# A change to a kernel

A Trainium2 kernel in Tile for eight cores. Each change is traced through the code before it is run; then its result is given, and at the end why.

## The inputs

From the reference program:

~~~python
kernel_name = 'mk_conv_attn_hybrid_d2_conv_nchw256_r2_dcbaa4'
~~~

The reference program's inputs, by name, type and shape, before any split over the cores:

~~~text
x: bfloat16 [4, 128, 32, 32]
L0_conv_Wq: bfloat16 [16, 128]
L0_conv_bq: bfloat16 [16]
L0_conv_Wk: bfloat16 [16, 128]
L0_conv_bk: bfloat16 [16]
L0_conv_Wv: bfloat16 [128, 128]
L0_conv_bv: bfloat16 [128]
L0_conv_gamma: bfloat16 [1]
L1_attn_qkv_w: bfloat16 [128, 2048]
L1_attn_qkv_b: bfloat16 [2048]
L1_attn_lunchbox: bfloat16 [128, 32]
L1_attn_proj_w: bfloat16 [1024, 128]
L1_attn_proj_b: bfloat16 [128]
L1_ffn_router_w: bfloat16 [8, 128]
L1_ffn_w1: bfloat16 [8, 341, 128]
L1_ffn_w2: bfloat16 [8, 128, 341]
L1_ffn_w3: bfloat16 [8, 341, 128]
~~~

## The kernel

This version passes the check below.

~~~python
import concourse.bass as bass
import concourse.tile as tile
from concourse import mybir
from concourse.masks import make_identity
from concourse.replica_groups import get_cc_xor_peer_info
BF = mybir.dt.bfloat16
F32 = mybir.dt.float32
AF = mybir.ActivationFunctionType
OP = mybir.AluOpType
AX = mybir.AxisListType
ET = mybir.EngineType
NE = 8
NH = 341
OFF = (0, 128, 213)
CUT = (0, 256, 384, 512)
OUT = ((0,), (1, 2))
def input_shard_spec():
    return {"x": (("core_a", "core_b"), None, None, None)}
def _popcount(info):
    return bin(info.peer_dma_mask).count("1")
def kernel(tc, ins, outs):
    nc = tc.nc
    out = outs[0][:, :, :, :]
    ins = {k: a[tuple(slice(None) for _ in a.shape)] for k, a in ins.items()}
    with (
        tc.sbuf_pool(name="const", bufs=1) as cp,
        tc.sbuf_pool(name="work", bufs=4) as wp,
        tc.manual_schedule(),
    ):
        _body(tc, nc, ins, out, cp, wp)
def _body(tc, nc, ins, out, cp, wp):
    def sb(name, shape, dt=BF):
        return cp.tile(shape, dt, name=name)
    def route(arm, to_rank):
        return get_cc_xor_peer_info(arm.logical, (arm.logical % 8) ^ to_rank, node_id_4=arm.node_id_4)
    def flat(a):
        return a.rearrange("p a b -> p (a b)")
    ps1 = tc.psum_pool(name="ps1", bufs=1)
    pp = ps1.__enter__()
    S = [pp.tile([128, 2, 512], F32, name=f"S{k}") for k in range(3)]
    K = [pp.tile([128, 512], F32, name=f"K{k}") for k in range(2)]
    KB = [k[:].bitcast(BF) for k in K]
    SB = [flat(k[:]).bitcast(BF) for k in S]
    xs = sb("xs", [128, 2, 512])
    ident = sb("ident", [128, 128])
    perm = sb("perm", [128, 128])
    wqk = sb("wqk", [16, 2, 128])
    bqc = sb("bqc", [16, 1])
    wv = sb("wv", [128, 128])
    gam = sb("gam", [128, 1])
    bvr = sb("bvr", [1, 128])
    pbr = sb("pbr", [1, 128])
    pbb = sb("pbb", [128, 128])
    tpb = sb("tpb", [128, 2, 128], F32)
    qkvw = sb("qkvw", [128, 2, 512])
    brow = sb("brow", [8, 128])
    lb = sb("lb", [128, 32])
    pw = sb("pw", [128, 8, 128])
    rw = sb("rw", [8, 128])
    w1t = sb("w1t", [128, 2656])
    w3t = sb("w3t", [128, 2656])
    wtl = sb("wtl", [128, 2, 128])
    wtt = sb("wtt", [128, 2, 128])
    w2t = sb("w2t", [128, 3, 1024])
    ones = sb("ones", [1, 128])
    junk = sb("junk", [128, 512])
    eps5 = sb("eps5", [128, 1], F32)
    permf = sb("permf", [128, 128], F32)
    xin = ins["x"][0].rearrange("c h w -> c (h w)")
    nc.sync.dma_start(out=wqk[:, 1, :], in_=ins["L0_conv_Wk"])
    for arm in tc.SwitchCoreId([ET.SP], n=128):
        s = arm.logical % 2
        nc.sync.dma_start(out=xs[:, 0, :], in_=xin[:, 512 * s:512 * (s + 1)])
        nc.sync.dma_start(out=xs[:, 1, :], in_=xin[:, 512 * (1 - s):512 * (2 - s)])
    nc.sync.dma_start(out=wv[:], in_=ins["L0_conv_Wv"])
    nc.scalar.dma_start(out=wqk[:, 0, :], in_=ins["L0_conv_Wq"])
    nc.scalar.preload_act_table_set("natural_log_exp_and_others")
    nc.scalar.dma_start(out=rw[:], in_=ins["L1_ffn_router_w"])
    nc.scalar.dma_start(out=lb[:], in_=ins["L1_attn_lunchbox"])
    nc.vector.memset(junk[:], 0.0)
    nc.vector.memset(ones[:], 1.0)
    nc.vector.memset(eps5[:], 1e-5)
    lno = [sb(f"lno{k}", [128, 258]) for k in range(2)]
    for k in range(2):
        nc.vector.memset(lno[k][:, 256:258], 0.0)
    make_identity(nc, ident[:])
    nc.gpsimd.dma_start(out=bqc[:], in_=ins["L0_conv_bq"].unsqueeze(1))
    nc.gpsimd.dma_start(out=gam[:], in_=ins["L0_conv_gamma"].unsqueeze(0).to_broadcast([128, 1]))
    nc.gpsimd.dma_start(out=bvr[:], in_=ins["L0_conv_bv"].unsqueeze(0))
    nc.gpsimd.dma_start(out=pbr[:], in_=ins["L1_attn_proj_b"].unsqueeze(0))
    for arm in tc.SwitchCoreId([ET.Pool], n=128):
        s = arm.logical % 2
        for qv in range(2):
            lo = 1024 * qv + 512 * s
            nc.gpsimd.dma_start(out=qkvw[:, qv, :], in_=ins["L1_attn_qkv_w"][:, lo:lo + 512])
            nc.gpsimd.dma_start(
                out=brow[4 * qv:4 * qv + 4, :],
                in_=ins["L1_attn_qkv_b"][lo:lo + 512].rearrange("(h d) -> h d", h=4),
            )
        for hf in range(2):
            nc.gpsimd.tensor_copy(
                out=perm[:, 64 * hf:64 * hf + 64], in_=ident[:, 64 * (hf ^ s):64 * (hf ^ s) + 64]
            )
    nc.gpsimd.tensor_copy(out=permf[:], in_=perm[:])
    w1f = ins["L1_ffn_w1"].rearrange("e h c -> (e h) c")
    w3f = ins["L1_ffn_w3"].rearrange("e h c -> (e h) c")
    w2f = ins["L1_ffn_w2"].rearrange("e c h -> (e c) h")
    for j in range(3):
        nc.sync.dma_start_transpose(out=w2t[:, j, :], in_=w2f[:, OFF[j]:OFF[j] + 128])
    nc.sync.dma_start_transpose(out=w1t[:], in_=w1f[0:2656, :])
    nc.sync.dma_start_transpose(out=w3t[:], in_=w3f[0:2656, :])
    nc.sync.dma_start(out=pw[:], in_=ins["L1_attn_proj_w"].rearrange("(j d) c -> d j c", j=8))
    nc.sync.dma_start(out=wtl[:, 0, :], in_=w1f[2600:2728, :])
    nc.sync.dma_start(out=wtl[:, 1, :], in_=w3f[2600:2728, :])
    nc.sync.dma_start(out=pbb[:], in_=ins["L1_attn_proj_b"].unsqueeze(0).to_broadcast([128, 128]))
    lnp = [sb(f"lnp{k}", [128, 258]) for k in range(2)]
    NP = len(CUT) - 1
    ya = [sb(f"ya{g}", [128, 8, CUT[o[-1] + 1] - CUT[o[0]]]) for g, o in enumerate(OUT)]
    yo = [sb(f"yo{g}", [128, CUT[o[-1] + 1] - CUT[o[0]]]) for g, o in enumerate(OUT)]
    ccx = tc.collective(
        replica_groups=[list(range(8))], shared_outs=[lnp[0][:], lnp[1][:]] + [y[:] for y in ya], sems=2 + NP
    )
    cc = ccx.__enter__()
    def warm(n, ps, cols=128):
        for _ in range(n):
            nc.tensor.matmul(ps[:, 0:cols], junk[:, 0:128], junk[:, 0:cols], start=True, stop=True)
    a_sb = sb("a_sb", [128, 128])
    b_sb = sb("b_sb", [128, 1], F32)
    u = sb("u", [128, 512])
    wvt = sb("wvt", [128, 128])
    vt = sb("vt", [128, 8, 128])
    gamf = sb("gamf", [128, 1], F32)
    xres = sb("xres", [128, 512])
    warm(5, S[1][:, 1, :], 512)
    warm(1, S[1][:, 1, :])
    nc.tensor.matmul(S[2][:, 0, 0:128], wqk[:, 0, :], wqk[:, 1, :], start=True, stop=True)
    nc.tensor.matmul(S[2][:, 0, 128:129], wqk[:, 1, :], bqc[:], start=True, stop=True)
    nc.vector.tensor_scalar(out=a_sb[:], in0=S[2][:, 0, 0:128], scalar1=0.25, scalar2=None, op0=OP.mult)
    nc.vector.tensor_scalar(out=b_sb[:], in0=S[2][:, 0, 128:129], scalar1=0.25, scalar2=None, op0=OP.mult)
    warm(4, S[1][:, 1, :])
    nc.tensor.matmul(S[1][:, 0, 0:128], a_sb[:], xs[:, 0, 0:128], start=True, stop=True)
    nc.tensor.matmul(S[2][:, 0, 0:384], a_sb[:], xs[:, 0, 128:512], start=True, stop=True)
    nc.tensor.transpose(KB[1][:, 0:128], wv[:], ident[:])
    nc.vector.tensor_scalar(out=u[:, 0:128], in0=S[1][:, 0, 0:128], scalar1=b_sb[:], scalar2=None, op0=OP.add)
    nc.scalar.activation(out=u[:, 128:512], in_=S[2][:, 0, 0:384], func=AF.Identity, bias=b_sb[:])
    nc.vector.tensor_copy(out=wvt[:], in_=KB[1][:, 0:128])
    nc.vector.tensor_copy(out=gamf[:], in_=gam[:])
    rs = sb("rs", [128, 4], F32)
    nmax = sb("nmax", [128, 4], F32)
    rr = sb("rr", [128, 4], F32)
    t = sb("t", [128, 4, 128], F32)
    lnt = sb("lnt", [128, 4, 128])
    mv = sb("mv", [128, 4, 2], F32)
    st = sb("st", [128, 4, 6], F32)
    lv = sb("lv", [128, 4], F32)
    rstd = sb("rstd", [128, 4], F32)
    mv2 = sb("mv2", [128, 4, 2], F32)
    st2 = sb("st2", [128, 4, 6], F32)
    lv2 = sb("lv2", [128, 4], F32)
    rstd2 = sb("rstd2", [128, 4], F32)
    p = [sb(f"p{i}", [128, 1024]) for i in range(4)]
    pt = [sb(f"pt{i}", [128, 8, 128]) for i in range(4)]
    nmr = sb("nmr", [128, 4], F32)
    def scores(i):
        for b in range(2):
            nc.tensor.matmul(S[i % 3][:, b, :], u[:, 128 * i:128 * i + 128], xs[:, b, :], start=True, stop=True)
    def rowmax(i):
        nc.vector.tensor_reduce(
            out=nmax[:, i:i + 1], in_=flat(S[i % 3][:]), axis=AX.X, op=OP.max, negate=True
        )
    def expo(i):
        nc.scalar.activation(
            out=p[i][:], in_=flat(S[i % 3][:]), func=AF.Exp, bias=nmax[:, i:i + 1], accum_out=rs[:, i:i + 1]
        )
    def values(half):
        nc.tensor.matmul(
            K[1 - half][:], ones[:], bvr[:].unsqueeze(1).to_broadcast([1, 4, 128]), start=True, stop=False,
            skip_group_check=True,
        )
        for m in range(4):
            nc.tensor.matmul(
                K[1 - half][:, 128 * m:128 * m + 128], xs[:, half, 128 * m:128 * m + 128], wvt[:], start=False,
                stop=m == 3, skip_group_check=True,
            )
    def values_out(half):
        nc.scalar.activation(
            out=flat(vt[:, 4 * half:4 * half + 4, :]), in_=K[1 - half][:], func=AF.Copy, scale=gamf[:]
        )
    def ptrans(i, m0, m1, ps):
        for m in range(m0, m1):
            nc.tensor.transpose(ps[:, 128 * (m - m0):128 * (m - m0) + 128], p[i][:, 128 * m:128 * m + 128], ident[:])
    def pcopy(i, m0, m1, ps, eng):
        eng(out=flat(pt[i][:, m0:m1, :]), in_=ps[:, 0:128 * (m1 - m0)])
    def o_slot(i):
        return K[i % 2][:, 0:128]
    def attend(i):
        for m in range(8):
            nc.tensor.matmul(o_slot(i), pt[i][:, m, :], vt[:, m, :], start=m == 0, stop=m == 7)
    def recip(i):
        nc.vector.reciprocal(out=rr[:, i:i + 1], in_=rs[:, i:i + 1])
    def t_out(i):
        nc.vector.scalar_tensor_tensor(
            out=t[:, i, :], in0=o_slot(i), scalar=rr[:, i:i + 1], in1=xres[:, 128 * i:128 * i + 128],
            op0=OP.mult, op1=OP.add,
        )
    def bn(src, i, st, mv):
        nc.vector.bn_stats(out=st[:, i, :], in_=src[:, i, :])
    def ag(i, st, mv):
        nc.vector.bn_aggr(out=mv[:, i, :], in_=st[:, i, :])
    def root(i, mv, lv, rstd, n=1):
        j = i + n
        nc.scalar.activation(out=lv[:, i:j], in_=mv[:, i:j, 1], func=AF.Ln, bias=eps5[:])
        nc.scalar.activation(out=rstd[:, i:j], in_=lv[:, i:j], func=AF.Exp, scale=-0.5)
    def norm(dst, src, i, mv, rstd):
        nc.vector.tensor_scalar(
            out=dst[:, i, :], in0=src[:, i, :], scalar1=mv[:, i, 0:1], scalar2=rstd[:, i:i + 1],
            op0=OP.subtract, op1=OP.mult,
        )
    def norm_act(dst, src, i, mv, rstd):
        nc.scalar.activation(
            out=dst[:, i, :], in_=src[:, i, :], func=AF.Identity, scale=rstd[:, i:i + 1], bias=nmr[:, i:i + 1]
        )
    def shift(i, mv, rstd, n=1):
        nc.vector.scalar_tensor_tensor(
            out=nmr[:, i:i + n], in0=mv[:, i:i + n, 0], scalar=-1.0, in1=rstd[:, i:i + n], op0=OP.mult, op1=OP.mult
        )
    def lntrans(k):
        for q in range(2):
            nc.tensor.transpose(BB[2 * k][:, 128 * q:128 * q + 128], lnt[:, 2 * k + q, :], ident[:])
    def lnout(k):
        with nc.allow_low_precision(reason="the sum is an operand of a bf16 matmul"):
            nc.scalar.activation(
                out=lno[k][:, 0:256], in_=BB[2 * k][:, 0:256], func=AF.Copy, accum_out=lno[k][:, 256:257]
            )
    scores(0)
    values(0)
    scores(1)
    values(1)
    scores(2)
    rowmax(0)
    values_out(0)
    expo(0)
    rowmax(1)
    values_out(1)
    expo(1)
    scores(3)
    rowmax(2)
    ptrans(0, 0, 8, KB[1])
    for i in range(4):
        nc.tensor.transpose(KB[0][:, 128 * i:128 * i + 128], xs[:, 0, 128 * i:128 * i + 128], ident[:])
    expo(2)
    rowmax(3)
    expo(3)
    nc.vector.tensor_copy(out=xres[:], in_=KB[0][:, 0:512])
    ptrans(1, 0, 8, SB[1])
    pcopy(0, 0, 8, KB[1], nc.vector.tensor_copy)
    pcopy(1, 0, 8, SB[1], nc.vector.tensor_copy)
    ptrans(2, 0, 4, SB[2])
    ptrans(2, 4, 8, SB[2][:, 1024:2048])
    attend(0)
    pcopy(2, 0, 4, SB[2], nc.vector.tensor_copy)
    pcopy(2, 4, 8, SB[2][:, 1024:2048], nc.scalar.copy)
    nc.vector.reciprocal(out=rr[:], in_=rs[:])
    t_out(0)
    attend(1)
    ptrans(3, 0, 4, SB[0])
    ptrans(3, 4, 8, SB[1])
    pcopy(3, 0, 4, SB[0], nc.scalar.copy)
    bn(t, 0, st, mv)
    t_out(1)
    pcopy(3, 4, 8, SB[1], nc.vector.tensor_copy)
    attend(2)
    attend(3)
    bn(t, 1, st, mv)
    ag(0, st, mv)
    t_out(2)
    ag(1, st, mv)
    root(0, mv, lv, rstd, 2)
    bn(t, 2, st, mv)
    t_out(3)
    ag(2, st, mv)
    root(2, mv, lv, rstd)
    bn(t, 3, st, mv)
    ag(3, st, mv)
    norm(lnt, t, 0, mv, rstd)
    norm(lnt, t, 1, mv, rstd)
    root(3, mv, lv, rstd)
    norm(lnt, t, 2, mv, rstd)
    norm(lnt, t, 3, mv, rstd)
    ps1.__exit__(None, None, None)
    ps2 = tc.psum_pool(name="ps2", bufs=1, reuse_waits="tile")
    pq = ps2.__enter__()
    B = [pq.tile([128, 512], F32, name=f"B{k}") for k in range(8)]
    BB = [k[:].bitcast(BF) for k in B]
    nc.tensor.matmul(B[4][:, 0:8], brow[:], ident[0:8, 0:8], start=True, stop=True)
    nc.tensor.matmul(B[4][:, 8:16], rw[:], ident[0:8, 0:8], start=True, stop=True)
    def m_slot(h):
        return B[(6, 7, 4, 5)[h]][:, 0:128]
    def mix_start(h):
        if h < 2:
            nc.tensor.matmul(m_slot(h), ones[:], pbr[:], start=True, stop=False)
            nc.tensor.matmul(m_slot(h), permf[:], t[:, h, :], start=False, stop=False)
        else:
            nc.tensor.matmul(m_slot(h), permf[:], tpb[:, h - 2, :], start=True, stop=False)
    mix_start(0)
    mix_start(1)
    for j in range(8):
        nc.tensor.matmul(B[4][:, 128:256], ident[:], pw[:, j, :], start=j == 0, stop=j == 7)
    lntrans(0)
    lnout(0)
    if True:
        def send():
            for arm in tc.SwitchCoreId([ET.Pool], n=128):
                r = route(arm, (arm.logical % 8) ^ 1)
                for k in range(2):
                    cc.remote_dma(
                        lnp[k][:], lno[k][:], remote_sem=cc.sems[k], pid=r.peer_pid,
                        routing_id=r.peer_routing_id, dma_engine_mask=r.peer_dma_mask,
                    )
        def receive(k):
            for arm in tc.SwitchCoreId([ET.Pool], n=128):
                r = route(arm, (arm.logical % 8) ^ 1)
                cc.wait_inc(cc.sems[k], _popcount(r), acquire=[lnp[k][:]])
        v = sb("v", [128, 4, 2, 2, 256])
        rwt = sb("rwt", [128, 8])
        bvh = sb("bvh", [128, 4], F32)
        lsum = sb("lsum", [128, 1], F32)
        lsc = sb("lsc", [128, 1], F32)
        bql = sb("bql", [128, 4], F32)
        g = sb("g", [128, 4], F32)
        bvg = sb("bvg", [128, 4])
        pws = sb("pws", [128, 128])
        def vbank(sl, k, b):
            return B[((1, 3), (0, 2), (1, 3), (0, 2))[2 * sl + k][b]]
        def vproj(sl, k, heads=range(4)):
            src = (lno, lnp)[sl][k]
            for h in heads:
                nc.tensor.matmul(
                    vbank(sl, k, h // 2)[:, 256 * (h % 2):256 * (h % 2) + 256], qkvw[:, 1, 128 * h:128 * h + 128],
                    src[:, 0:256], start=True, stop=True,
                )
        def vout(sl, k, b, eng):
            eng(
                out=v[:, 2 * b:2 * b + 2, sl, k, :],
                in_=vbank(sl, k, b)[:, 0:512].rearrange("p (h n) -> p h n", h=2),
            )
        def qproj(sl, k):
            for h in range(4):
                nc.tensor.matmul(
                    B[5][:, h:h + 1], qkvw[:, 0, 128 * h:128 * h + 128], (lno, lnp)[sl][k][:, 256:257],
                    start=sl + k + h == 0, stop=sl + k == 2, skip_group_check=True,
                )
        lntrans(1)
        lnout(1)
        for w in range(2):
            nc.tensor.transpose(BB[4][:, 512 + 128 * w:640 + 128 * w], wtl[:, w, :], ident[:])
        send()
        for i in range(2):
            nc.gpsimd.tensor_tensor(out=tpb[:, i, :], in0=t[:, 2 + i, :], in1=pbb[:], op=OP.add)
        vproj(0, 0)
        qproj(0, 0)
        vout(0, 0, 0, nc.scalar.copy)
        nc.vector.tensor_reduce(out=lsum[:], in_=lb[:], axis=AX.X, op=OP.add)
        nc.vector.tensor_copy(out=bvh[:], in_=B[4][:, 4:8])
        nc.vector.tensor_scalar(out=lsc[:], in0=lsum[:], scalar1=128.0 ** -0.5, scalar2=None, op0=OP.mult)
        nc.vector.tensor_copy(out=rwt[:], in_=B[4][:, 8:16])
        nc.vector.tensor_scalar(
            out=bql[:], in0=B[4][:, 0:4], scalar1=lsc[:], scalar2=1024.0, op0=OP.mult, op1=OP.mult
        )
        nc.vector.tensor_copy(out=pws[:], in_=B[4][:, 128:256])
        nc.vector.tensor_copy(out=flat(wtt[:]), in_=BB[4][:, 512:768])
        vout(0, 0, 1, nc.vector.tensor_copy)
        vproj(0, 1)
        qproj(0, 1)
        vout(0, 1, 0, nc.scalar.copy)
        vout(0, 1, 1, nc.vector.tensor_copy)
        receive(0)
        qproj(1, 0)
        vproj(1, 0, (0, 1))
        vout(1, 0, 0, nc.scalar.copy)
        receive(1)
        qproj(1, 1)
        vproj(1, 1, (0, 1))
        vproj(1, 0, (2, 3))
        vproj(1, 1, (2, 3))
        mix_start(2)
        nc.vector.scalar_tensor_tensor(
            out=g[:], in0=B[5][:, 0:4], scalar=lsc[:], in1=bql[:], op0=OP.mult, op1=OP.add
        )
        pg = [sb(f"pg{h}", [128, 8, 128]) for h in range(4)]
        def scale_proj(h, j0=0, j1=8):
            nc.vector.tensor_scalar(
                out=pg[h][:, j0:j1, :], in0=pw[:, j0:j1, :], scalar1=g[:, h:h + 1], scalar2=None, op0=OP.mult
            )
        nc.gpsimd.tensor_tensor(
            out=flat(pg[3][:]), in0=flat(pw[:]), in1=g[:, 3:4].to_broadcast([128, 1024]), op=OP.mult
        )
        nc.gpsimd.memset(w2t[0:43, 2, :], 0.0)
        scale_proj(0, 0, 4)
        scale_proj(0, 4, 8)
        nc.vector.tensor_tensor(out=bvg[:], in0=bvh[:], in1=g[:], op=OP.mult)
        vout(1, 1, 0, nc.scalar.copy)
        vout(1, 0, 1, nc.scalar.copy)
        scale_proj(1)
        scale_proj(2)
        vout(1, 1, 1, nc.scalar.copy)
        t2b = sb("t2b", [128, 4, 128])
        xn = sb("xn", [128, 4, 128])
        xt = sb("xt", [128, 2, 2, 256])
        def mix(h):
            vh = v[:, h].rearrange("d a b (p j) -> d (a b p) j", j=8)
            for j in range(8):
                nc.tensor.matmul(m_slot(h), vh[:, :, j], pg[h][:, j, :], start=False, stop=False)
            nc.tensor.matmul(
                m_slot(h), bvg[:, h:h + 1].to_broadcast([128, 128]), pws[:], start=False, stop=True
            )
        def stats(h):
            nc.vector.bn_stats(out=st2[:, h, :], in_=m_slot(h))
        def norm2(h):
            nc.vector.tensor_scalar(
                out=xn[:, h, :], in0=m_slot(h), scalar1=mv2[:, h, 0:1], scalar2=rstd2[:, h:h + 1],
                op0=OP.subtract, op1=OP.mult,
            )
        def plain(h):
            nc.scalar.copy(out=t2b[:, h, :], in_=m_slot(h))
        xp = (BB[0], BB[2])
        def xtrans(h):
            for kind, m in ((0, ident), (1, perm)):
                lo = 256 * kind + 128 * (h % 2)
                nc.tensor.transpose(xp[h // 2][:, lo:lo + 128], xn[:, h, :], m[:])
        mix_start(3)
        for h in range(4):
            mix(h)
        stats(0)
        ag(0, st2, mv2)
        root(0, mv2, lv2, rstd2)
        plain(0)
        stats(1)
        ag(1, st2, mv2)
        root(1, mv2, lv2, rstd2)
        plain(1)
        stats(2)
        norm2(0)
        ag(2, st2, mv2)
        root(2, mv2, lv2, rstd2)
        stats(3)
        ag(3, st2, mv2)
        root(3, mv2, lv2, rstd2)
        norm2(1)
        xtrans(0)
        warm(2, B[1], 512)
        norm2(2)
        xtrans(1)
        warm(1, B[1], 512)
        norm2(3)
        nc.scalar.preload_act_table_set("silu_and_others")
        plain(2)
        for kind in range(2):
            nc.vector.tensor_copy(out=xt[:, 0, kind, :], in_=xp[0][:, 256 * kind:256 * kind + 256])
        xtrans(2)
        xtrans(3)
        for kind in range(2):
            nc.vector.tensor_copy(out=xt[:, 1, kind, :], in_=xp[1][:, 256 * kind:256 * kind + 256])
        nc.vector.tensor_copy(out=t2b[:, 3, :], in_=m_slot(3))
        lg = B[3][:, 0:32].rearrange("p (i e) -> p i e", i=4)
        sg = sb("sg", [128, 24, 512])
        hh = sb("hh", [128, 24, 512])
        xe = [sb(f"xe{e}", [128, 512]) for e in range(NE)]
        def wchunk(wt, tail, c):
            e, j = divmod(c, 3)
            if e == NE - 1 and j == 2:
                return wtt[:, tail, :]
            return wt[:, e * NH + OFF[j]:e * NH + OFF[j] + 128]
        def up1_bank(c):
            return B[(0, 1, 2, 7, 3, 4, 0, 1, 2, 7, 3, 4)[c] if c < 12 else (2, 4)[c % 2]]
        def up1_half(c, k):
            nc.tensor.matmul(
                up1_bank(c)[:, 256 * k:256 * k + 256], wchunk(w1t, 0, c), xt[:, k, 1, :], start=True, stop=True
            )
        def up1(c, mm=True, act=True):
            b = up1_bank(c)
            if mm:
                nc.tensor.matmul(b[:, :], wchunk(w1t, 0, c), xt[:, :, 1, :], start=True, stop=True)
            if act:
                nc.scalar.activation(out=sg[:, c, :], in_=b[:, :], func=AF.Silu)
        HP = (4, 9, 14, 18)
        def up3(c):
            b = B[(5, 0, 1)[c % 3]]
            nc.tensor.matmul(b[:, :], wchunk(w3t, 1, c), xe[c // 3][:], start=True, stop=True)
            if c in HP:
                h3 = wp.tile([128, 512], BF, name="h3")
                nc.scalar.copy(out=h3[:, :], in_=b[:, :])
                nc.gpsimd.tensor_tensor(out=hh[:, c, :], in0=sg[:, c, :], in1=h3[:, :], op=OP.mult)
            else:
                nc.vector.tensor_tensor(out=hh[:, c, :], in0=sg[:, c, :], in1=b[:, :], op=OP.mult)
        def y_ps(a):
            return B[(7, 3, 6)[a]][:, 0:CUT[a + 1] - CUT[a]]
        def residual(a):
            n = CUT[a + 1] - CUT[a]
            for q in range(n // 128):
                nc.tensor.matmul(
                    y_ps(a)[:, 128 * q:128 * q + 128], t2b[:, CUT[a] // 128 + q, :], perm[:], start=q == 0,
                    stop=False, skip_group_check=True,
                )
        def down(c, a):
            e, j = divmod(c, 3)
            nc.tensor.matmul(
                y_ps(a), w2t[:, j, 128 * e:128 * e + 128], hh[:, c, CUT[a]:CUT[a + 1]],
                start=False, stop=c == 23, skip_group_check=True,
            )
        for k in range(2):
            for i in (2 * k, 2 * k + 1):
                nc.tensor.matmul(
                    lg[:, i, :], xt[:, k, 0, 128 * (i % 2):128 * (i % 2) + 128], rwt[:], start=True, stop=True
                )
            for c in range(2):
                up1_half(c, k)
        up1(0, mm=False)
        m8 = sb("m8", [128, 4, 8], F32)
        for i in range(4):
            nc.vector.max(out=m8[:, i, :], in_=lg[:, i, :])
        ld = sb("ld", [128, 4, 8], F32)
        nc.vector.tensor_tensor(out=ld[:], in0=lg, in1=m8[:, :, 0:1].to_broadcast([128, 4, 8]), op=OP.subtract)
        sel = sb("sel", [128, 4, 8], F32)
        nc.vector.tensor_tensor(out=sel[:], in0=lg, in1=m8[:, :, 1:2].to_broadcast([128, 4, 8]), op=OP.is_ge)
        th = sb("th", [128, 4, 8], F32)
        nc.scalar.activation(out=th[:], in_=ld[:], func=AF.Tanh, scale=0.5)
        up1(1, mm=False)
        up1(2)
        up1(3)
        for c in range(4, 10):
            up1(c, act=False)
        rc = sb("rc", [128, 4, 8], F32)
        se9 = sb("se9", [128, 4, 8], F32)
        nc.vector.tensor_scalar(out=se9[:], in0=sel[:], scalar1=1e-9, scalar2=None, op0=OP.add)
        nc.vector.tensor_scalar(out=rc[:], in0=th[:], scalar1=-1.0, scalar2=1.0, op0=OP.mult, op1=OP.add)
        nc.vector.reciprocal(out=rc[:], in_=rc[:])
        ws = sb("ws", [128, 4, 8], F32)
        qz = sb("qz", [128, 4, 8], F32)
        nc.vector.scalar_tensor_tensor(
            out=qz[:], in0=rc[:], scalar=0.5, in1=se9[:], op0=OP.subtract, op1=OP.mult
        )
        nc.vector.scalar_tensor_tensor(
            out=ws[:], in0=rc[:], scalar=0.5, in1=sel[:], op0=OP.subtract, op1=OP.mult
        )
        zd = sb("zd", [128, 4], F32)
        nc.vector.tensor_reduce(out=zd[:], in_=qz[:], axis=AX.X, op=OP.add)
        nc.vector.reciprocal(out=zd[:], in_=zd[:])
        gt = sb("gt", [128, 4, 8], F32)
        nc.vector.tensor_tensor(
            out=gt[:], in0=ws[:], in1=zd[:].unsqueeze(2).to_broadcast([128, 4, 8]), op=OP.mult
        )
        xg = [sb(f"xg{e}", [128, 4, 128]) for e in range(NE)]
        def gate(e, lo=0):
            nc.gpsimd.tensor_tensor(
                out=xg[e][:, lo:, :], in0=xn[:, lo:, :], in1=gt[:, lo:, e:e + 1].to_broadcast([128, 4 - lo, 128]),
                op=OP.mult,
            )
        def gated(e):
            ps = B[6][:].bitcast(BF)[:, 0:512]
            for q in range(4):
                nc.tensor.transpose(ps[:, 128 * q:128 * q + 128], xg[e][:, q, :], perm[:])
            nc.vector.tensor_copy(out=xe[e][:], in_=ps)
        gtb = sb("gtb", [128, 4, 8])
        nc.vector.tensor_copy(out=gtb[:], in_=gt[:])
        for i in range(3):
            nc.vector.tensor_scalar(
                out=xg[0][:, i, :], in0=xn[:, i, :], scalar1=gt[:, i, 0:1], scalar2=None, op0=OP.mult
            )
        gate(0, 3)
        gate(1)
        for i in range(4):
            nc.tensor.matmul(B[5][0:8, 128 * i:128 * i + 128], gtb[:, i, :], perm[:], start=True, stop=True)
        gT = sb("gT", [8, 512])
        up1(4, mm=False)
        up1(5, mm=False)
        nc.scalar.copy(out=gT[:], in_=B[5][0:8, :])
        for c in range(6, 10):
            up1(c, mm=False)
        gated(0)
        up1(10)
        up1(11)
        gb = [sb(f"gb{e}", [128, 512]) for e in range(NE)]
        for e in range(2, NE):
            nc.sync.dma_start(
                out=gb[e][:], in_=gT[e:e + 1, :].unsqueeze(1).to_broadcast([1, 128, 512])
            )
        def spread(e):
            nc.gpsimd.tensor_tensor(
                out=xe[e][:].rearrange("c (a n) -> c a n", a=2), in0=xt[:, :, 1, :],
                in1=gb[e][:].rearrange("c (a n) -> c a n", a=2), op=OP.mult,
            )
        spread(2)
        spread(3)
        LAG = 8
        EARLY = {3: ((0, 0),), 4: ((0, 1), (1, 0)), 5: ((1, 1), (2, 0)), 6: ((2, 1), (3, 0)), 7: ((3, 1),)}
        nb = 4
        n1 = 12
        for c in range(24 + LAG):
            if c < 24:
                up3(c)
                if c in HP:
                    for e in ((4, 5), (6, 7), (), ())[HP.index(c)]:
                        spread(e)
                if c == 0:
                    gated(c // 3 + 1)
                while n1 < 24 and n1 - 9 < (4 if c in (2, 3) else min(c, 6 + (c - 6) * 10 / 15)):
                    up1(n1)
                    n1 += 1
            for k, a in EARLY.get(c, ()):
                for b in OUT[a]:
                    if k == 0:
                        residual(b)
                    down(k, b)
            if c >= 4 + LAG:
                k = c - LAG
                down({18: 19, 19: 20, 20: 18}.get(k, k), 0)
            if c > 27:
                down(nb, 1)
                nb += 1
        for c in range(nb, 24):
            down(c, 1)
        for c in range(4, 24):
            down(c, 2)
        of = out.rearrange("b c h w -> c b (h w)").rearrange("c b (s n) -> c b s n", s=2)
        for g, pieces in enumerate(OUT):
            for a in pieces:
                lo = CUT[a] - CUT[pieces[0]]
                (nc.vector.tensor_copy if a == 2 else nc.scalar.copy)(
                    out=yo[g][:, lo:lo + CUT[a + 1] - CUT[a]], in_=y_ps(a)
                )
        for arm in tc.SwitchCoreId([ET.Pool, ET.SP], n=128):
            rank = arm.logical % 8
            for g, pieces in enumerate(OUT):
                lo, hi = CUT[pieces[0]], CUT[pieces[-1] + 1]
                if rank:
                    r = route(arm, 0)
                    for a in pieces:
                        cols = slice(CUT[a] - lo, CUT[a + 1] - lo)
                        cc.remote_dma(
                            ya[g][:, rank, cols], yo[g][:, cols], remote_sem=cc.sems[2 + a], pid=r.peer_pid,
                            routing_id=r.peer_routing_id, dma_engine_mask=r.peer_dma_mask,
                        )
                else:
                    total = sum(
                        _popcount(get_cc_xor_peer_info(arm.logical ^ q, q, node_id_4=arm.node_id_4))
                        for q in range(1, 8)
                    )
                    nc.sync.dma_start(out=of[:, 0, 0, lo:hi], in_=yo[g][:])
                    for a in pieces:
                        cc.wait_inc(cc.sems[2 + a], total, acquire=[ya[g][:]])
                    by = ya[g][:].rearrange("c (b s) n -> c b s n", s=2)
                    nc.sync.dma_start(out=of[:, :, 1, lo:hi], in_=by[:, :, 1, :])
                    nc.sync.dma_start(out=of[:, 1:4, 0, lo:hi], in_=by[:, 1:4, 0, :])
        ccx.__exit__(None, None, None)
        ps2.__exit__(None, None, None)
~~~

## The check

Each version is built for the chip and then run in the instruction-level simulator with its race detector on. The run must end, and the outputs must be finite and agree with the reference within bounds. A version can fail by a data race, a semaphore race, a deadlock, NaN or inf, wrong values, a read of memory that it has not written, or a refusal by the build. The simulator fills memory that was never written with NaN and refuses most reads of bytes that still belong to an earlier tile. Tile gives a tile its slot at its first write; tiles of one tag take their slots in the order in which the code first writes them, while other ready work may be reordered; a deadlock over slots is found when the kernel is built.

## Change 1, to the kernel above

~~~diff
--- before.py
+++ after.py
@@ -72,8 +72,8 @@
         s = arm.logical % 2
         nc.sync.dma_start(out=xs[:, 0, :], in_=xin[:, 512 * s:512 * (s + 1)])
         nc.sync.dma_start(out=xs[:, 1, :], in_=xin[:, 512 * (1 - s):512 * (2 - s)])
-    nc.sync.dma_start(out=wv[:], in_=ins["L0_conv_Wv"])
     nc.scalar.dma_start(out=wqk[:, 0, :], in_=ins["L0_conv_Wq"])
+    nc.scalar.dma_start(out=wv[:], in_=ins["L0_conv_Wv"])
     nc.scalar.preload_act_table_set("natural_log_exp_and_others")
     nc.scalar.dma_start(out=rw[:], in_=ins["L1_ffn_router_w"])
     nc.scalar.dma_start(out=lb[:], in_=ins["L1_attn_lunchbox"])
@@ -131,13 +131,12 @@
     vt = sb("vt", [128, 8, 128])
     gamf = sb("gamf", [128, 1], F32)
     xres = sb("xres", [128, 512])
-    warm(5, S[1][:, 1, :], 512)
-    warm(1, S[1][:, 1, :])
+    warm(4, S[1][:, 1, :], 512)
     nc.tensor.matmul(S[2][:, 0, 0:128], wqk[:, 0, :], wqk[:, 1, :], start=True, stop=True)
-    nc.tensor.matmul(S[2][:, 0, 128:129], wqk[:, 1, :], bqc[:], start=True, stop=True)
     nc.vector.tensor_scalar(out=a_sb[:], in0=S[2][:, 0, 0:128], scalar1=0.25, scalar2=None, op0=OP.mult)
-    nc.vector.tensor_scalar(out=b_sb[:], in0=S[2][:, 0, 128:129], scalar1=0.25, scalar2=None, op0=OP.mult)
     warm(4, S[1][:, 1, :])
+    nc.tensor.matmul(K[0][:, 0:1], wqk[:, 1, :], bqc[:], start=True, stop=True)
+    nc.vector.tensor_scalar(out=b_sb[:], in0=K[0][:, 0:1], scalar1=0.25, scalar2=None, op0=OP.mult)
     nc.tensor.matmul(S[1][:, 0, 0:128], a_sb[:], xs[:, 0, 0:128], start=True, stop=True)
     nc.tensor.matmul(S[2][:, 0, 0:384], a_sb[:], xs[:, 0, 128:512], start=True, stop=True)
     nc.tensor.transpose(KB[1][:, 0:128], wv[:], ident[:])
@@ -350,10 +349,10 @@
                     B[5][:, h:h + 1], qkvw[:, 0, 128 * h:128 * h + 128], (lno, lnp)[sl][k][:, 256:257],
                     start=sl + k + h == 0, stop=sl + k == 2, skip_group_check=True,
                 )
+        for w in range(2):
+            nc.tensor.transpose(BB[5][:, 128 * w:128 * w + 128], wtl[:, w, :], ident[:])
         lntrans(1)
         lnout(1)
-        for w in range(2):
-            nc.tensor.transpose(BB[4][:, 512 + 128 * w:640 + 128 * w], wtl[:, w, :], ident[:])
         send()
         for i in range(2):
             nc.gpsimd.tensor_tensor(out=tpb[:, i, :], in0=t[:, 2 + i, :], in1=pbb[:], op=OP.add)
@@ -368,7 +367,7 @@
             out=bql[:], in0=B[4][:, 0:4], scalar1=lsc[:], scalar2=1024.0, op0=OP.mult, op1=OP.mult
         )
         nc.vector.tensor_copy(out=pws[:], in_=B[4][:, 128:256])
-        nc.vector.tensor_copy(out=flat(wtt[:]), in_=BB[4][:, 512:768])
+        nc.vector.tensor_copy(out=flat(wtt[:]), in_=BB[5][:, 0:256])
         vout(0, 0, 1, nc.vector.tensor_copy)
         vproj(0, 1)
         qproj(0, 1)
~~~

### Trace

1. The hunks in order.
 - Hunk 1: the load of `wv` moves from the SP queue to the Activation queue, after the `wqk[:, 0, :]` load.
 - Hunk 2a: the warm-up becomes `warm(4, S[1][:, 1, :], 512)`; the 128-column one goes.
 - Hunk 2b: the `bqc` matmul and the `b_sb` scaling move after `warm(4, ...)`, from `S[2][:, 0, 128:129]` to `K[0][:, 0:1]`.
 - Hunk 3: the two `wtl` transposes move ahead of `lntrans(1)`, from `BB[4][:, 512:768]` to `BB[5][:, 0:256]`.
 - Hunk 4: the copy into `wtt` reads `BB[5][:, 0:256]`, at its old place in the code.

2. The `wv` load. Is every byte written before the first read? The destination is still `wv[:]`, [128, 128], and the source is the same input. The first reader is `nc.tensor.transpose(KB[1][:, 0:128], wv[:], ident[:])`, later in the code and through the same tile, so the tracked dependency carries the DMA's completion to PE. A plain load is legal from the Activation queue. Closed.

3. The warm-ups. They write `S[1][:, 1, :]` from `junk`, and no output reads those results. The next consumer of that half is `scores(1)` at b = 1, with `start=True` over all 512 columns. Fewer warm-ups change timing only.

4. `K[0][:, 0:1]`. The operands are `wqk[:, 1, :]`, [16, 128], and `bqc`, [16, 1], giving [128, 1] in PSUM, which is legal. VectorE reads that column into `b_sb` in SBUF. Could a later `K[0]` writer destroy it first? The next one is `values(1)`, which writes `K[1 - 1]`; it follows the read in the code and the tile is the same, so it waits. `u` reads `b_sb` after its write. In `S[2]`, `a_sb` reads columns 0:128 before the 384-column matmul overwrites them. Closed on data and on banks.

5. First write of `B[5]`. In ps1 the tiles take two banks each for S0, S1, S2, then one for K0 and K1, so `B[5]` would be the second bank of `S[2]` if ps2 lays out in the same order. Its last ps1 reader is `pcopy(2, 4, 8, SB[2][:, 1024:2048], nc.scalar.copy)`, earlier in the code. ps2 has `reuse_waits="tile"`, so the new first writer inherits the wait that `qproj(0, 0)` had. `wtl` is filled by the earlier SP loads, and moving the transposes ahead of `lntrans(1)` makes no cycle, since those loads depend on nothing in this phase.

6. Overlap within `B[5]`. The transposes fill bf16 columns 0..127 at w = 0 and 128..255 at w = 1. In fp32 columns that is 0..63 and 64..127. `qproj` writes `B[5][:, h:h + 1]`, fp32 columns 0..3, which are bf16 columns 0..7. Does any `qproj` stand between the transposes and the copy? The order is: transposes, `lntrans(1)`, `lnout(1)`, `send()`, `vproj(0, 0)`, `qproj(0, 0)`, `vout(0, 0, 0, ...)`, then the vector block with `nc.vector.tensor_copy(out=flat(wtt[:]), in_=BB[5][:, 0:256])`. So `qproj(0, 0)` does stand between. The scope is `tc.manual_schedule()`, and in any case dependencies follow the order in which the code touches the tile: the copy is ordered after `qproj(0, 0)`, not before it.

7. What each qproj trip does. At sl = 0, k = 0, h = 0, `start` is true; the Trainium skill's PSUM page says this clears the bank's written-bits, not its data, and overwrites the addressed column. Trips h = 1, 2, 3 find clear bits and overwrite columns 1, 2, 3. `qproj(0, 1)` comes after the copy and waits for it. At the copy, bf16 columns 0..7 thus hold four fp32 partial sums per partition, and columns 8..255 hold the transposed weights. There is no race: PE, then VectorE, ordered.

8. Which values are corrupted. `wtt[:, 0, 0:8]` receives columns 0..7. `wchunk(w1t, 0, 23)` has e = 7, j = 2 and returns `wtt[:, 0, :]`; so `up1(23)` computes hidden rows 0..7 of chunk 23 from bit patterns of fp32 sums. `wtt[:, 1, :]`, bf16 columns 128..255, is untouched.

9. Do these rows reach the output? Chunk j = 2 starts at OFF[2] = 213 and chunk 1 ends at 255, so its first 43 rows repeat chunk 1. `nc.gpsimd.memset(w2t[0:43, 2, :], 0.0)` zeroes them in the down projection. For finite values, `down(23, a)` therefore multiplies rows 0..7 by zero and the corruption would vanish. The remaining question is whether the values are finite.

10. Bit patterns. Each fp32 sum splits into two bf16 words. The high half is an ordinary truncated value. The low half holds the low 16 mantissa bits of a sum of 128 bf16 products; its bf16 exponent field is eight of those bits, close to uniform. All ones, meaning NaN or inf, has a chance near 1/256. Per core there are 4 x 128 = 512 low halves, about two such words expected; over eight cores about sixteen. Exponents just below all ones can also overflow in the `up1` sums.

11. Propagation. One NaN word in column m makes the whole row m of `up1_bank(23)` NaN for every token, since the contraction runs over all 128 partitions; an inf word gives infinities of both signs or NaN. Silu writes it to `sg[:, 23, :]`, `up3(23)` multiplies it into `hh[:, 23, :]`, and c = 23 is not in HP, so VectorE takes it directly. In `down(23, a)` the zero weight times NaN or inf is NaN, summed into all 128 output channels of `y_ps(a)` for those tokens. `yo` and then the output carry it.

12. Weighing. Hunks 1 and 2 close. The overwrite of `BB[5][:, 0:8]` is certain on every schedule. Its finite part is hidden by the zero rows of `w2t`; its NaN and inf patterns are not, and with about sixteen expected over the cores their absence is very unlikely. The forecast is that NaN turns up in the feed-forward and reaches the output; a run without any such pattern would come out right.

Verdict before the run: it produces NaN or inf (chance of passing: 4 in 100).

### Result

The version produced NaN or inf.

~~~text
concourse.bass_interp.WorkerFailure: Worker process crashed during simulation: 1 (exit code 1), 2 (exit code 1), 3 (exit code 1), 4 (exit code 1), 5 (exit code 1), 6 (exit code 1), 7 (exit code 1), 8 (exit code 1)
Worker 1 raised bass_rust.NonfiniteError: B5_1384 has 1 nan elements, 0.0030517578125%
(The other workers' errors are in this exception's `raised`, and on stderr.)
~~~

## Trying a fix

Steps 6, 7 and 10 found this fault. The message's 0.0030517578125% is 1 in 32768, the 128 x 256 elements read from `BB[5][:, 0:256]`. The copy must precede `qproj(0, 0)`; moving it keeps the transposes early and needs no accumulating bank read mid-group.

~~~diff
--- before.py
+++ after.py
@@ -352,4 +352,5 @@
         for w in range(2):
             nc.tensor.transpose(BB[5][:, 128 * w:128 * w + 128], wtl[:, w, :], ident[:])
+        nc.vector.tensor_copy(out=flat(wtt[:]), in_=BB[5][:, 0:256])
         lntrans(1)
         lnout(1)
@@ -368,5 +369,4 @@
         )
         nc.vector.tensor_copy(out=pws[:], in_=B[4][:, 128:256])
-        nc.vector.tensor_copy(out=flat(wtt[:]), in_=BB[5][:, 0:256])
         vout(0, 0, 1, nc.vector.tensor_copy)
         vproj(0, 1)
~~~

The copy now reads only the two transposes' results, and `qproj(0, 0)` waits for it before it clears the written-bits and fills columns 0..3. VectorE waits earlier for PE, but those transposes need only `wtl`, `ident` and the free bank, so no cycle arises. No space is added. What remains is a fault behind the stop, in code that is otherwise unchanged; that weighs little. Chance of passing: 93 in 100.

The patched version passed the check.

The run confirms that the copy placed ahead of `qproj(0, 0)` removes the fault; the patched version was not run on a chip. The patch cures it, and gives up any start of `qproj(0, 0)` before the copy. "The copy must precede `qproj(0, 0)`" is too strong: with the copy at its old place, bf16 columns 512:768 of `BB[5]` are also clear of `qproj`, whose `start` clears the bank's written-bits and not its data. No hunk of change 1 was tested alone.

## Why change 1 failed

The rule comes from the code: two bitcast views of one tile share its bytes, and an order between their accesses does not keep those bytes apart. Before the change the transposes used `BB[4][:, 512:768]`, fp32 columns 256..383, where nothing else wrote between the transposes and the copy.

On the chip the code's order would overwrite the weights as well (not run).

The trace in hindsight. The verdict was right, by the right cause. Step 6 decided it, with fp32 columns 0..3 laid over bf16 columns 0..7; step 10 supplied the NaN patterns.

Step 12 is false where it says "NaN turns up in the feed-forward and reaches the output": the run stopped earlier, at the read for the copy into `wtt`. Step 11's path to the output was therefore not run.

Step 10's estimate, 4 x 128 / 256 = 2 words a core, rests on a guess of nearly uniform low bits; worker 1 shows one. The result settles the doubt whether such a pattern occurs. The other seven workers' errors are not printed and are likely of the same kind. The patched version passed, so no second fault that the check can see stood behind this one.

To carry over. When a scratch result moves to another PSUM bank, convert its bf16 columns to fp32 columns and compare them with every write to that bank between its producer and its reader. Ordered accesses can still destroy each other's bytes, and fp32 halves read as bf16 can be NaN.
